# A change to a kernel

A Trainium2 kernel in raw Bass. Each change is traced through the code before it is run; then its result is given, and at the end why.

## The inputs

The reference program's inputs, by name, type and shape:

~~~text
x: float32 [8192, 64]
adj: int32 [8192, 8192]
L0_gnn_entity_embs: float32 [8192, 64]
L0_gnn_W: float32 [64, 64]
L0_gnn_a: float32 [128, 1]
L1_gnn_W: float32 [2, 64, 64]
L1_gnn_lin_w: float32 [2, 128, 32]
L1_gnn_lin_b: float32 [2, 32]
L1_gnn_attn: float32 [2, 32, 1]
L1_gnn_mlp_w: float32 [192, 64]
L1_gnn_mlp_b: float32 [64]
~~~

## The kernel

This version passes the check below. Parts that the changes do not touch are left out, as marked.

~~~python
from contextlib import ExitStack
import concourse.bass as bass
from concourse import mybir
ALU = mybir.AluOpType
ACT = mybir.ActivationFunctionType
F32 = mybir.dt.float32
BF16 = mybir.dt.bfloat16
FP8 = mybir.dt.float8e4
I32 = mybir.dt.int32
U8 = mybir.dt.uint8
U16 = mybir.dt.uint16
ONE8 = 56
AX = mybir.AxisListType.X
P = 128
N = 8192
C = 64
HID = 32
CE = C + 1
NT = N // P
BI = 512
RT = BI // P
NB = N // BI
CW = 1024
UNITS = N // CW * RT
MV = 4
MU = UNITS // MV
MT = NT // MV
NU = NB * UNITS
MR = 6
PRO = UNITS + 14
X_AT = 7
UB_AT = UNITS + 3
AFTER = 20
SS = 4
HB = 32
LV = 16
SPACE = 14
E_LOW = 22
EDGE_FLIP = 0x38383838
LEVELS = float(HB * LV - 2)
NLAYER = 3
ALPHA = 0.2
BIG = 9.0e15
EPS = 1e-5
QUAD = 4
PAIRLAG = 2
DEN = 2 * QUAD
DLAG = 3
ADDED = (0, 1, 2, 3, 4, 5)
ADDLAG = 15
DEN_ORDER = (0, 1, 2, 3, 4, 6, 5, 7)
ADDS = 6
RSTD_AT = 3
LAST_RING = 6
TS = 3 * QUAD
ES = 5
BANKS = (ES, ES + 1, ES)
AHEAD = 3
HALF = 64
ACT_TILES = ((2, 5), (), ())
ON_ACT = tuple(frozenset(j for j in range(AHEAD, NT) if j % 7 in ks) for ks in ACT_TILES)
WC = 2 * C + 2
SEQ_SETUP = 4
SEQ_START = 14
SEQ_HEAD = 12
SEQ_TAIL = (9, 5, 9)
T_EVAC = 4
T_DEN = 5
T_TURN = 8
T_A = 13
T_EXP = 15
T_B = 20
T_C = 23
T_HT = 24
T_HTE = 25
T_OUT = 27
T_OUTE = 28
T_Y = 35
T_D = 40
T_COL = 2
T_COLSUM = 4
T_COLRED = 10
T_COLTURN = 16
T_FSUM = 20
T_XOR = (29, 32, 39, 42)
T_HIST = (33, 36, 40, 43)
T_HCOPY = 45
T_FOLD = 47
T_HEAD = 51
T_HEADT = 56
T_ROWS = 57
T_UA = 63
def units_at(b):
    if b == 0:
        first, count = PRO, 2 * UNITS + AFTER - PRO
    else:
        first, count = (b + 1) * UNITS + AFTER, UNITS
    at = {}
    for k in range(count):
        if first + k < NU:
            at.setdefault(k * NT // count, []).append(first + k)
    return at
def build(nc, x, adj, ent, W0, a0, W12, lin_w, lin_b, attn, mlp_w, mlp_b, out):
    with ExitStack() as ctx:
        def sb(name, shape, dt=F32):
            return ctx.enter_context(nc.sbuf_tensor(name, shape, dt))
        def ps(name, shape, dt=F32):
            return ctx.enter_context(nc.psum_tensor(name, shape, dt))
        def sem(name):
            return ctx.enter_context(nc.semaphore(name))
        nt_d = [nc.dram_tensor(f"nt_d{m}", [NB, P, MT * BI], U8).ap() for m in range(MV)]
        u_d = nc.dram_tensor("u_d", [NLAYER, N], F32).ap()
        xy_d = nc.dram_tensor("xy_d", [2, N, 2 * C], F32).ap()
        def as_probs(a):
            return a.rearrange("p s w -> p (s w)").bitcast(F32).rearrange("p (s w) -> p s w", w=BI)
        nt = sb("nt", [P, 2, MV, MT * BI], U8)
        mi = sb("mi", [P, MR, 2 * CW], U8)
        edges = sb("edges", [P, 2, MT * BI], U8)
        stage = sb("stage", [P, SS, CW], I32)
        feat = sb("feat", [P, 2, NT, CE])
        prob = sb("prob", [P, TS, BI])
        ub = sb("ub", [P, 2, BI])
        cb = sb("cb", [P, 2, BI])
        ua = sb("ua", [P, 2, BI])
        xin = sb("xin", [P, RT, 2 * C])
        acc_s = sb("acc_s", [P, BI])
        halves = sb("halves", [P, CE])
        turnw = sb("turnw", [P, CE])
        diffs = xin[0:C, 3, :]
        g = sb("g", [P, RT, CE])
        z = sb("z", [P, RT, C])
        e = sb("e", [P, RT, C])
        hn = sb("hn", [P, RT, C])
        ht = sb("ht", [CE, BI])
        urow = sb("urow", [RT, P])
# ... lines 136 to 177 left out
        attc = sb("attc", [HID, 2, 2])
        wld = xin[0:C, 0:NLAYER, 0:C]
        ident = sb("ident", [P, P])
        identb = sb("identb", [P, P], BF16)
# ... lines 182 to 198 left out
        s_twe = sem("turning_weights_out")
        s_cs = sem("column_sums_by_strip")
        s_cse = sem("column_sums_out")
        s_ct = sem("column_sums_added")
        s_cr = sem("column_sums_reduced")
        s_colseq = sem("column_sum_steps")
        s_fs1 = sem("feature_sum_by_channel")
        s_fs1e = sem("feature_sum_by_channel_out")
        s_x0 = sem("x_landed")
        s_q0 = sem("a_spread")
        s_w0 = sem("w0row_done")
        s_w0e = sem("w0row_out")
        s_prep = sem("prep_steps")
        s_pt = sem("prep_turned")
        s_pte = sem("prep_turned_out")
        s_one = sem("ones_column_set")
        s_feat0 = sem("entity_features_landed")
        s_ust = sem("u_rows_stored")
        s_fsum = sem("feature_sum_done")
        s_fsume = sem("feature_sum_out")
        s_start = sem("layer_start_done")
        s_stage = [sem(f"adjacency_landed{i}") for i in range(SS)]
        s_mask = sem("mask_unit_made")
        s_turn = [sem(f"mask_turned{i}") for i in range(2 * MV)]
        s_xor = sem("edges_made")
        s_oneh = sem("levels_on_columns")
        s_cols = sem("score_columns_made")
        s_hist = sem("edges_counted")
        s_hse = sem("counts_out")
        s_fold = sem("counts_turned")
        s_mload = [sem(f"mask_loaded{i}") for i in range(2 * MV)]
        s_mst = [sem(f"mask_stored{i}") for i in range(2 * MV)]
        s_ub = [sem("ub_landed0"), sem("ub_landed1")]
        s_xin = sem("xin_landed")
        s_prime = sem("banks_primed")
        s_fill = sem("scores_started_by_dve")
        s_filla = sem("scores_started_by_act")
        s_z = sem("scores_masked")
        s_p = sem("probs_done")
        s_main = sem("probs_used")
        s_den = sem("probs_in_denominators")
        s_two = [sem(f"probs_added_by_two{i}") for i in range(ADDS)]
        s_setup = sem("setup_steps")
        s_startseq = sem("layer_start_steps")
        s_colm = sem("v_bounds_by_partition")
        s_cmt = sem("v_bounds_turned")
        s_dg = sem("v_bounds_on_diagonal")
        s_cms = sem("v_bounds_spread")
        s_headseq = sem("head_steps")
        s_tailseq = [sem(f"tail_steps{l}") for l in range(NLAYER)]
        s_split = sem("maxima_split")
        s_mt = sem("maxima_turned")
        s_mte = sem("maxima_rows_out")
        s_cb = sem("maxima_spread")
        s_cbe = sem("maxima_spread_out")
        s_ua = sem("ua_done")
        s_acce = sem("sums_out")
        s_dene = sem("denominators_out")
        s_gt = sem("sums_turned")
        s_ga = sem("tail_a_done")
        s_ex = sem("tail_exp_done")
        s_mom = sem("variance_done")
        s_rstd = sem("rstd_done")
        s_h = sem("features_done")
        s_htt = sem("features_turned")
        s_hte = sem("features_columns_out")
        s_om = sem("next_products")
        s_oe = sem("next_products_out")
        s_y = sem("output_sums_done")
        s_x1 = sem("x1_stored")
        s_mom2 = sem("last_variance_done")
        s_rstd2 = sem("last_rstd_done")
        s_fin = sem("result_done")
        s_out = sem("result_stored")
        def blk(l, b):
            return l * NB + b
        def tile(l, b, j):
            return (l * NB + b) * NT + j
        def half_block(buf, m, j):
            g, o = divmod(j, 2)
            v = buf.rearrange("p (g i o) -> p g o i", g=MT // 2, o=2)
            return v[:, g, o, :].bitcast(FP8)
        spare = stage[:, :, :].rearrange("p s w -> p (s w)").bitcast(U8).rearrange("p (e w) -> p e w", w=MT * BI)
        def edge_place(l, b, m):
            if l > 0 and b == 0 and m >= 2:
                return spare[:, m - 2, :]
            return edges[:, m % 2, :]
        def landed(l, b, m):
            if l == 0:
                return s_turn[b % 2 * MV + m], 16 * RT * (b // 2 + 1)
            return s_mload[b % 2 * MV + m], 16 * ((l - 1) * (NB // 2) + b // 2 + 1)
        def places(b, j):
            n = (b * NT + j) // QUAD % LAST_RING
            buf = (prob[:, :, :], prob[:, :, :], prob[:, :, :], as_probs(mi[:, 0:QUAD, :]),
                   as_probs(stage[:, :, :]), as_probs(stage[:, :, :]))[n]
            return buf, (0, QUAD, 2 * QUAD, 0, 0, QUAD)[n] + j % QUAD
        def weights(l, b, j):
            if l < 2:
                return prob[:, tile(l, b, j) % TS, :]
            buf, o = places(b, j)
            return buf[:, o, :]
        def added(b, g, h):
            n = 2 * (b * len(ADDED) + ADDED.index(g)) + h
            return s_two[n % ADDS], 16 * (n // ADDS + 1)
        def den_done(b, g):
            return dens(2, b, DEN_ORDER.index(g) + 1)
        def bank(l, j):
            n = j % BANKS[l]
            return den[:, :] if n == ES else eps[:, n, :]
        def freed(l, b, j):
            if j >= BANKS[l]:
                return tile(l, b, j) - BANKS[l] + 1
            k = l if b else l - 1
            last = max(i for i in range(NT) if i % BANKS[k] == j % BANKS[k])
            return tile(l, b, last) - NT + 1
        def den_blocks(l, b):
            return b if l == 0 else (l - 1) * NB + b
        def pairs(l, b, n):
            return (l * NB + b) * (NT // 2) + n
        def dens(l, b, n):
            return den_blocks(l, b) * (NT // DEN) + n
        def started(l, b, j, on_act):
            def some(k, n):
                return sum((i in ON_ACT[k]) == on_act for i in range(n))
            return NB * sum(some(k, NT) for k in range(l)) + b * some(l, NT) + some(l, j + 1)
        def ub_count(l, b, par):
            in_layer = 16 * ((b - par) // 2 + 1)
            return 16 * l * (NB // 2) + in_layer
        def blocks(body):
            for b in range(NB):
                body(b, b % 2, b < NB - 1, b > 0)
# ... lines 330 to 334 left out
        def _(sp):
            n_w = 0
            def w_load(dst, src):
                sp.dma_start(dst, src).then_inc(s_w, 16)
            def adj_load(h):
                b, u = divmod(h, UNITS)
                m, r, c = u // MU, u % MU // 2, u % 2
                if h >= SS:
                    sp.wait_ge(s_mask, h - SS + 1)
                sp.dma_start(stage[:, h % SS, :], adj_v[b, 2 * m + c, r]).then_inc(s_stage[h % SS], 16)
# ... lines 345 to 361 left out
            def ub_load(l, b, par):
                if not (l == 0 and b < 2):
                    sp.wait_ge(s_z, tile(l, b - 1, 0))
                sp.dma_start(ub[:, par, :], u_d[l:l + 1, bass.ds(b * BI, BI)].broadcast_to([P, BI])).then_inc(
                    s_ub[par], 16)
            def xin_load(l, b):
                sp.dma_start(xin[:, :, :], xy_v[l - 1, b]).then_inc(s_xin, 16)
            def xin_free(l, b):
                if b == 0 and l == 2:
                    return
                if l < 2:
                    sp.wait_ge(s_x1, 16 * blk(l, b))
                else:
                    sp.wait_ge(s_mom2, b)
            def turn(h):
                b, u = divmod(h, UNITS)
                par, m, r = b % 2, u // MU, u % MU // 2
                sp.wait_ge(s_mask, h + 1)
                if b >= 2 and r == 0:
                    sp.wait_ge(s_z, tile(0, b - 2, (m + 1) * MT))
                    sp.wait_ge(s_mst[par * MV + m], 16 * (b // 2))
                if (b, m, r) == (1, 0, 0):
                    sp.wait_ge(s_prep, 4)
                dst = nt[:, par, m, :].bitcast(U16).rearrange("p (g i) -> p g i", g=MT // 2)
                sp.dma_start_transpose(dst[:, :, r * P:(r + 1) * P],
                                       mi[:, h // 2 % MR, :].bitcast(U16)).then_inc(s_turn[par * MV + m], 16)
            def unit(h):
                if h + SS < NU:
                    adj_load(h + SS)
                if h % 2 == 1:
                    turn(h)
                if h % MU == 3 and h > MU:
                    store(h // MU - 1)
            def store(n):
                b, m = divmod(n, MV)
                par = b % 2
                sp.wait_ge(s_turn[par * MV + m], 16 * RT * (b // 2 + 1))
                sp.dma_start(nt_d[m][b], nt[:, par, m, :]).then_inc(s_mst[par * MV + m], 16)
            def mask_load(l, b, m):
                if b >= 2:
                    sp.wait_ge(s_z, tile(l, b - 2, (m + 1) * MT))
                sp.dma_start(nt[:, b % 2, m, :], nt_d[m][b]).then_inc(s_mload[b % 2 * MV + m], 16)
# ... lines 404 to 410 left out
            for l in range(NLAYER):
# ... lines 412 to 416 left out
                def body(b, par, head, tail):
# ... lines 418 to 420 left out
                    if l == 0:
                        ub_at = min((t for t in units_at(b) if t >= 10), default=NT)
                        for t, hs_ in sorted(units_at(b).items()):
                            if t == ub_at:
# ... lines 425 to 452 left out
        def _(pool):
# ... lines 454 to 470 left out
            def tail(l, b):
                if l == 0:
                    pool.wait_ge(s_mom, blk(l, b) + 1)
                    nc.gpsimd.tensor_tensor(rstd[:, :], mom2[:, :], half[:, :], ALU.pow).then_inc(s_rstd, 1)
                if l < 2:
                    pool.wait_ge(s_oe, 4 * blk(l, b) + 4)
                    nc.gpsimd.dma_start(u_d[l + 1, bass.ds(b * BI, BI)].rearrange("(r p) -> r p", p=P),
                                        urow[:, :]).then_inc(s_ust, 16)
                    pool.wait_ge(s_y, blk(l, b) + 1)
                    nc.gpsimd.dma_start(xy_v[l, b], xin[:, :, :]).then_inc(s_x1, 16)
            def last_rstd(b):
                pool.wait_ge(s_mom2, b + 1)
                nc.gpsimd.tensor_tensor(rstd[:, :], mom2[:, :], half[:, :], ALU.pow).then_inc(s_rstd2, 1)
            def result(b):
                pool.wait_ge(s_fin, b + 1)
                nc.gpsimd.dma_start(out_v[b], pj[:, :, :]).then_inc(s_out, 16)
            def add_probs(b, g):
                for h in range(2):
                    pool.wait_ge(s_main, pairs(2, b, 4 * g + 2 * h + 2))
                    buf, o = places(b, DEN * g + QUAD * h)
                    nc.gpsimd.dma_start(buf[:, o:o + 2, :], buf[:, o + 2:o + 4, :], accum_op=ALU.add).then_inc(
                        added(b, g, h)[0], 16)
            for l in range(2):
                for b in range(NB):
                    tail(l, b)
            for b in range(NB):
                for g in range(NT // DEN):
                    if g == RSTD_AT and b > 0:
                        last_rstd(b - 1)
                    if g in ADDED:
                        add_probs(b, g)
                    if g == RSTD_AT and b > 0:
                        result(b - 1)
            last_rstd(NB - 1)
            result(NB - 1)
        @block.scalar
        def _(act):
            for l in range(NLAYER):
                act.wait_ge(s_wt, l + 1)
                nc.scalar.activation(wt[:, l, 0:C], misc[0:C, 0:C], ACT.Copy).then_inc(s_wte, 1)
            for l in range(1, NLAYER):
                act.wait_ge(s_wuv, l)
                nc.scalar.activation(wcat[:, l - 1, C:C + 2], misc[0:CE, 0:2], ACT.Copy).then_inc(s_wcat, 1)
            act.wait_ge(s_tw, 1)
            nc.scalar.activation(turnw[:, 0:C], misc[:, 0:C], ACT.Copy).then_inc(s_twe, 1)
            act.wait_ge(s_w0, 1)
            nc.scalar.activation(w0row[:, :, :], misc[:, 0:2 * C].rearrange("p (s c) -> p s c", s=2),
                                 ACT.Copy).then_inc(s_w0e, 1)
            act.wait_ge(s_pt, 1)
            nc.scalar.activation(urow0, misc[0:NT, 0:P], ACT.Copy).then_inc(s_pte, 1)
            def start_scores(l, b, j, par):
                if not (l == 0 and b == 0 and j < ES):
                    act.wait_ge(s_p, freed(l, b, j))
                elif j == min(ON_ACT[l]):
                    act.wait_ge(s_prime, 1)
                if j == min(ON_ACT[l]):
                    act.wait_ge(s_ub[par], ub_count(l, b, par))
                nc.scalar.activation(bank(l, j), ub[:, par, :], ACT.Relu, bias=v8col[:, j:j + 1],
                                     scale=1.0 - ALPHA).then_inc(s_filla, 1)
            def probs(l, b, j):
                if l == 2 and j % DEN == 0:
                    ahead = LAST_RING * QUAD
                    if b == 0 and j == 0:
                        act.wait_ge(s_main, pairs(2, 0, 0))
                    elif b or j >= ahead:
                        c, i = divmod(b * NT + j - ahead, NT)
                        act.wait_ge(s_den, den_done(c, i // DEN))
                if l < 2 and tile(l, b, j) >= TS and j % 2 == 0:
                    old, i = divmod(tile(l, b, j) - TS, NT)
                    ol, ob = divmod(old, NB)
                    if ol == 1:
                        act.wait_ge(s_main, pairs(ol, ob, i // 2 + 1))
                    else:
                        act.wait_ge(s_den, dens(ol, ob, i // DEN + 1))
                act.wait_ge(s_z, tile(l, b, j) + 1)
                nc.scalar.activation(weights(l, b, j), bank(l, j), ACT.Exp,
                                     bias=v2col[:, j:j + 1]).then_inc(s_p, 1)
            def sums_out(l, b, par):
                act.wait_ge(s_main, pairs(l, b, NT // 2))
                nc.scalar.activation(acc_s[:, :], acc[:, :], ACT.Copy).then_inc(s_acce, 1)
            def denominators_out(l, b):
                act.wait_ge(s_den, dens(l, b, NT // DEN))
                nc.scalar.activation(den_s[:, :], den[:, :], ACT.Copy).then_inc(s_dene, 1)
            def tail_exp(l, b):
                act.wait_ge(s_ga, blk(l, b) + 1)
                nc.scalar.activation(e[:, :, :], e[:, :, :], ACT.Exp).then_inc(s_ex, 1)
            def columns_out(l, b):
                act.wait_ge(s_htt, blk(l, b) + 1)
                nc.scalar.activation(ht[0:C, :], misc[0:C, :], ACT.Copy).then_inc(s_hte, 1)
            def products_out(l, b, i):
                act.wait_ge(s_om, 4 * blk(l, b) + i + 1)
                if i < 2:
                    v = misc[:, 0:2 * WC].rearrange("p (r w) -> p r w", w=WC)
                    if l < 2:
                        d = (l + 1) % 2
                        if l == 0:
                            nc.scalar.activation(feat[:, d, bass.ds(b * RT + 2 * i, 2), 0:C - 1],
                                                 hn[:, 2 * i:2 * i + 2, 0:C - 1], ACT.Copy)
                        else:
                            nc.scalar.activation(feat[:, d, bass.ds(b * RT + 2 * i, 2), 0:C], v[:, :, 0:C], ACT.Copy)
                        nc.scalar.activation(vucol[:, d, :, bass.ds(b * RT + 2 * i, 2)].rearrange("p s r -> p r s"),
                                             v[:, :, C:C + 2], ACT.Copy)
                    if i == 0:
                        if l == 2 and not (b == 0):
                            act.wait_ge(s_out, 16 * b)
                        elif not (b == 0 and l == 0):
                            act.wait_ge(s_y, blk(l, b))
                    nc.scalar.activation(pj[:, 2 * i:2 * i + 2, :], v[:, :, C + 2:WC], ACT.Copy).then_inc(
                        s_oe, 3 if l == 2 and i == 1 else 1)
                elif l < 2:
                    act.wait_ge(s_ust, 16 + 16 * blk(l, b))
                    nc.scalar.activation(urow[:, :], misc[0:RT, 0:P], ACT.Copy).then_inc(s_oe, 2)
            def counts_out(l, b):
                act.wait_ge(s_hist, MV * (blk(l, b) + 1))
                nc.scalar.activation(hs[:, :], misc[:, :], ACT.Copy).then_inc(s_hse, 1)
            def maxima_out(l, b, par):
                act.wait_ge(s_mt, blk(l, b) + 1)
                nc.scalar.activation(mrow[0:3, par, :], miscb[0:3, 0:BI], ACT.Copy).then_inc(s_mte, 1)
            def rows_out(l, b, par):
                act.wait_ge(s_cb, blk(l, b) + 1)
                nc.scalar.activation(cb[:, par, :], misc[:, :], ACT.Copy).then_inc(s_cbe, 1)
            def tail_step(l, b, par, t):
                if t == T_EVAC:
                    sums_out(l, b, par)
                if t == T_DEN and l != 1:
                    denominators_out(l, b)
                if t == T_EXP:
                    tail_exp(l, b)
                if t == T_HTE:
                    columns_out(l, b)
                for i in range(3 if l < 2 else 2):
                    if t == T_OUTE + 2 * i:
                        products_out(l, b, i)
            for l in range(NLAYER):
                counts_out(l, 0)
                maxima_out(l, 0, 0)
                rows_out(l, 0, 0)
                def body(b, par, head, tail):
                    for t in range(NT):
                        if t > 0:
                            probs(l, b, t - 1)
                        elif tail:
                            probs(l, b - 1, NT - 1)
                        if t + AHEAD in ON_ACT[l]:
                            start_scores(l, b, t + AHEAD, par)
                        if tail:
                            tail_step(l, b - 1, 1 - par, t)
                        if b == 0 and t == T_COL:
                            act.wait_ge(s_cs, l + 1)
                            nc.scalar.activation(acc_s[:, :], misc[:, :], ACT.Copy).then_inc(s_cse, 1)
                        if b == 0 and l == 1 and t == T_FSUM:
                            act.wait_ge(s_fs1, 1)
                            nc.scalar.activation(acc_s[0:C, 0:P], misc[:, :][0:C, 0:P], ACT.Copy).then_inc(s_fs1e, 1)
                        if b == 0 and l == 1 and t == T_FSUM + 4:
                            act.wait_ge(s_fsum, 1)
                            nc.scalar.activation(fsum[:, :], misc[:, :][:, 0:CE], ACT.Copy).then_inc(s_fsume, 1)
                        if head and t == T_HCOPY:
                            counts_out(l, b + 1)
# ... lines 629 to 637 left out
        def _(pe):
# ... lines 639 to 667 left out
            def wait_started(l, b, j):
                on_act = j in ON_ACT[l]
                pe.wait_ge(s_filla if on_act else s_fill, started(l, b, j, on_act))
            def mask_cols(l, j, head, tail):
                first = j // 2 * 2 - 1
                whole = []
                if tail:
                    whole += [T_TURN, T_HT, T_OUT, T_OUT + 2] + [T_OUT + 4] * (l < 2)
                else:
                    whole += [T_COLSUM] + [T_COLTURN, T_FSUM + 2] * (l == 1)
                if head:
                    whole += [T_FOLD, T_HEADT, T_ROWS]
                return P if any(first <= t < first + 2 for t in whole) else HALF
            def mask_scores(l, b, j, par, cols):
                on_act = j in ON_ACT[l]
# ... lines 683 to 693 left out
            def count_edges(l, b, m):
                n = MV * blk(l, b) + m
                pe.wait_ge(s_xor, n + 1)
                for k in range(MT // 4):
                    for s in range(4):
                        j = 4 * k + s
                        mm = nc.tensor.matmul(misc[s * HB:(s + 1) * HB, :], oneh[:, m * MT + j, :],
                                              half_block(edge_place(l, b, m), m, j), start=(m == 0 and k == 0),
                                              stop=(m == MV - 1 and k == MT // 4 - 1), skip_group_check=True,
                                              tile_position=(0, s * HB))
                mm.then_inc(s_hist, 1)
            def turn_counts(l, b):
                pe.wait_ge(s_hse, blk(l, b) + 1)
                for r in range(RT):
                    mm = nc.tensor.matmul(misc[:, r * HB:(r + 1) * HB], hs[:, r * P:(r + 1) * P], fold[:, :],
                                          start=True, stop=True)
                mm.then_inc(s_fold, 1)
            def column_sums(l):
                for n in range(2):
                    for s in range(4):
                        j = 8 * (4 * n + s)
                        mm = nc.tensor.matmul(misc[:, :][s * 32:(s + 1) * 32, :], ones[:, 0:32],
                                              feat[:, l % 2, j:j + 8, 0:C], start=(n == 0), stop=(n == 1))
                mm.then_inc(s_cs, 1)
            def main(l, b, k):
                for i in range(2):
                    j = 2 * k + i
                    h = C * i
                    pe.wait_ge(s_p, tile(l, b, j) + 1)
                    if j == 0 and not (l == 0 and b == 0):
                        pe.wait_ge(s_acce, blk(l, b))
                    mm = nc.tensor.matmul(acc[h:h + C, :], feat[:, l % 2, j, 0:C], weights(l, b, j),
                                          start=(k == 0), stop=(k == NT // 2 - 1))
                return mm
            def denominators(l, b, k):
                if k == 0 and not (l == 0 and b == 0):
                    pe.wait_ge(s_dene, den_blocks(l, b))
                for i in range(QUAD):
                    mm = nc.tensor.matmul(den[32 * i:32 * i + 32, :], ones[:, 0:32], weights(l, b, QUAD * k + i),
                                          start=(k == 0), stop=(k == NT // QUAD - 1))
                return mm
            def eight_probs(b, g):
                if g == DEN_ORDER[0]:
                    pe.wait_ge(s_dene, den_blocks(2, b))
                if g in ADDED:
                    for h in range(2):
                        pe.wait_ge(*added(b, g, h))
                rounds = ((0, 1, 4, 5),) if g in ADDED else ((0, 1, 2, 3), (4, 5, 6, 7))
                for n, tiles in enumerate(rounds):
                    for i, j in enumerate(tiles):
# ... lines 744 to 747 left out
            def two_quads(l, b, g):
                denominators(l, b, 2 * g)
                denominators(l, b, 2 * g + 1).then_inc(s_den, 1)
            def bounds(l):
                pe.wait_ge(s_colm, l + 1)
                nc.tensor.transpose(misc[0:2, 0:P], cm[:, :], ident[:, :]).then_inc(s_cmt, 1)
                pe.wait_ge(s_dg, l + 1)
                nc.tensor.matmul(misc[:, 0:2], ones[0:2, :], dg[:, :], start=True, stop=True).then_inc(s_cms, 1)
                pe.wait_ge(s_startseq, SEQ_START * l + 2)
# ... lines 757 to 761 left out
            def turn_maxima(l, b):
                pe.wait_ge(s_split, blk(l, b) + 1)
                for r in range(RT):
                    mm = nc.tensor.transpose(miscb[0:3, r * P:(r + 1) * P], parts[:, r, 0:3], identb[:, :])
                mm.then_inc(s_mt, 1)
            def spread_maxima(l, b, par):
                pe.wait_ge(s_mte, blk(l, b) + 1)
                nc.tensor.matmul(misc[:, :], onesb[:, :], mrow[:, par, :], start=True, stop=True).then_inc(s_cb, 1)
            def tail_step(l, b, t):
# ... lines 771 to 784 left out
                if t == T_HT:
                    for r in range(RT):
                        mm = nc.tensor.transpose(misc[0:C, r * P:(r + 1) * P], hn[:, r, :], ident[:, :])
                    mm.then_inc(s_htt, 1)
                for i in range(2):
                    if t == T_OUT + 2 * i:
                        if i == 0:
                            pe.wait_ge(s_hte, blk(l, b) + 1)
                            if not (l == 0 and b == 0):
                                pe.wait_ge(s_oe, 4 * blk(l, b))
                        else:
                            pe.wait_ge(s_oe, 4 * blk(l, b) + 1)
                        for r in range(2):
                            w = C if l == 0 else 0
                            mm = nc.tensor.matmul(misc[:, r * WC + w:(r + 1) * WC],
                                                  ht[:, (2 * i + r) * P:(2 * i + r + 1) * P], wcat[:, l, w:WC],
                                                  start=True, stop=True)
                        mm.then_inc(s_om, 3 if l == 2 and i == 1 else 1)
                if t == T_OUT + 4 and l < 2:
                    pe.wait_ge(s_oe, 4 * blk(l, b) + 2)
                    nc.tensor.transpose(misc[0:RT, 0:P], vucol[:, (l + 1) % 2, 1, bass.ds(b * RT, RT)],
                                        ident[:, :]).then_inc(s_om, 2)
            for l in range(NLAYER):
                if l == 0:
                    pe.wait_ge(s_feat0, 16)
                else:
                    pe.wait_ge(s_oe, 4 * blk(l, 0))
                    bounds(l)
# ... lines 813 to 818 left out
                def body(b, par, head, tail):
                    for t in range(NT):
# ... lines 821 to 824 left out
                        if t % 2 == 1:
# ... lines 826 to 828 left out
                            elif tail:
                                main(l, b - 1, NT // 2 + k).then_inc(s_main, 1)
                        for g in DEN_ORDER if l == 2 else ():
                            at = DEN * (g + 1) + (ADDLAG if g in ADDED else DLAG)
                            if t == at:
                                eight_probs(b, g)
# ... lines 835 to 859 left out
                        if head and t == T_HIST[0]:
                            if tail:
                                pe.wait_ge(s_oe, 4 * blk(l, b))
                            else:
                                pe.wait_ge(s_fsume, l + 1)
                        for m in range(MV if head else 0):
                            if t == T_HIST[m]:
                                count_edges(l, b + 1, m)
# ... lines 868 to 876 left out
                if l == 0:
                    two_quads(l, NB - 1, NT // DEN - 1)
                for g in DEN_ORDER if l == 2 else ():
                    if DEN * (g + 1) + (ADDLAG if g in ADDED else DLAG) >= NT:
                        eight_probs(NB - 1, g)
                for t in range(NT):
# ... lines 883 to 886 left out
        def _(dve):
            dv = nc.vector
            def step(ins, seq, n):
                ins.then_inc(seq, 1)
                dve.wait_ge(seq, n)
            def make_mask(h):
                b, u = divmod(h, UNITS)
                n, c = h // MU, u % 2
                dve.wait_ge(s_stage[h % SS], 16 * (h // SS + 1))
                if u % MU == 0 and n >= 2:
                    s, count = landed(0, (n - 2) // MV, (n - 2) % MV)
                    dve.wait_ge(s, count)
                out = mi[:, h // 2 % MR, c * CW:(c + 1) * CW].rearrange("q (g p o) -> q g o p", p=P, o=2)
                src = stage[:, h % SS, :].rearrange("q (g o p) -> q g o p", p=P, o=2)
                dv.tensor_scalar(out, src, 0, ONE8, ALU.is_le, ALU.mult).then_inc(s_mask, 1)
            for h in range(SS):
                make_mask(h)
            dve.wait_ge(s_w, 16 * 14)
            for l in range(2):
                for s in range(2):
                    dv.tensor_tensor_reduce(out=acc_s[0:C, (2 * l + s) * HID:(2 * l + s + 1) * HID], in0=lin[:, l, s, :], in1=att[:, l, :], scale=1.0,
                                            scalar=0.0, op0=ALU.mult, op1=ALU.add,
                                            accum_out=q[:, l + 1, 1 - s:2 - s]).then_inc(s_setup, 1)
            dve.wait_ge(s_zero, 15)
            dve.wait_ge(s_const, 6)
            for h in range(2):
                ins = dv.tensor_scalar(diffs[:, h * C:(h + 1) * C], ident[0:C, 0:C], ident[0:C, C - 1:C], None,
                                       ALU.subtract)
            ins.then_inc(s_sp, 1)
            dv.tensor_tensor(turnw[:, C:CE], ident[:, C - 1:C], ident[:, P - 1:P], ALU.add).then_inc(s_sp, 1)
            for s in range(2):
                ins = dv.tensor_scalar(q0[:, s, :], ones[0:C, :], q[:, 0, s:s + 1], None, ALU.mult)
            ins.then_inc(s_q0, 1)
            def make_edges(l, b, m):
                n = MV * blk(l, b) + m
                s, count = landed(l, b, m)
                dve.wait_ge(s, count)
                if l > 0 and b == 0 and m >= 2:
                    dve.wait_ge(s_mask, NU)
                elif n >= 2:
                    dve.wait_ge(s_hist, n - 1)
                dv.tensor_scalar(edge_place(l, b, m).bitcast(I32), nt[:, b % 2, m, :].bitcast(I32), EDGE_FLIP, None,
                                 ALU.bitwise_xor).then_inc(s_xor, 1)
            def head(l, b, par, part):
                at = blk(l, b) * SEQ_HEAD
                if part == 0:
                    row_maxima(l, b, par, at)
                if part == 1:
                    split_first(l, b, at)
                if part == 2:
                    split_rest(at)
            def row_maxima(l, b, par, at):
                dve.wait_ge(s_fold, blk(l, b) + 1)
                u = vucol[:, l % 2, 1, bass.ds(b * RT, RT)]
                counts = misc[:, 0:RT * HB].bitcast(I32).rearrange("p (r k) -> p r k", k=HB)
                base = kstep[:, :].rearrange("p (o k) -> p o k", o=1).broadcast_to([P, RT, HB])
                step(dv.tensor_scalar(he[:, :, :], counts, 23, None, ALU.logical_shift_right), s_headseq, at + 1)
                step(dv.scalar_tensor_tensor(hx[:, :, :], he[:, :, :], 0, base, ALU.is_gt, ALU.mult), s_headseq, at + 2)
                step(dv.tensor_tensor(hx[:, :, :], hx[:, :, :], he[:, :, :], ALU.add), s_headseq, at + 3)
                step(dv.tensor_reduce(kmax[:, :], hx[:, :, :], AX, ALU.max), s_headseq, at + 4)
                dv.tensor_scalar(emp[:, par, :], kmax[:, :], 0.5, None, ALU.is_le)
                step(dv.tensor_scalar(vm[:, :], kmax[:, :], gst[:, 5:6], gst[:, 7:8], ALU.mult, ALU.add),
                     s_headseq, at + 5)
                step(dv.scalar_tensor_tensor(ns[:, :], vm[:, :], gst[:, 6:7], u, ALU.max, ALU.add),
                     s_headseq, at + 6)
                step(dv.scalar_tensor_tensor(nm[:, :], ns[:, :], ALPHA, ns[:, :], ALU.mult, ALU.max),
                     s_headseq, at + 7)
                step(dv.scalar_tensor_tensor(nm[:, :], u, ALPHA, nm[:, :], ALU.mult, ALU.subtract),
                     s_headseq, at + 8)
            def split_first(l, b, at):
                if not (l == 0 and b == 0):
                    dve.wait_ge(s_mt, blk(l, b))
                step(dv.tensor_copy(parts[:, :, 0], nm[:, :]), s_headseq, at + 9)
                step(dv.tensor_tensor(r1[:, :], nm[:, :], parts[:, :, 0], ALU.subtract), s_headseq, at + 10)
            def split_rest(at):
                step(dv.tensor_copy(parts[:, :, 1], r1[:, :]), s_headseq, at + 11)
                step(dv.tensor_tensor(nm[:, :], r1[:, :], parts[:, :, 1], ALU.subtract), s_headseq, at + 12)
                dv.tensor_copy(parts[:, :, 2], nm[:, :]).then_inc(s_split, 1)
            def spread(a):
                return a.rearrange("p (r o) -> p r o", o=1).broadcast_to([P, RT, C])
            def row_sums_to_means(src, seq, at):
                step(dv.tensor_reduce(mom[:, :], src, AX, ALU.add), seq, at + 1)
                dv.tensor_scalar(mom[:, :], mom[:, :], 1.0 / C, None, ALU.mult).then_inc(seq, 1)
            def variances(src):
                for r in range(RT):
                    ins = dv.tensor_tensor_reduce(out=z[:, r, :], in0=src[:, r, :], in1=src[:, r, :], scale=1.0 / C,
                                                  scalar=EPS, op0=ALU.mult, op1=ALU.add, accum_out=mom2[:, r:r + 1])
                return ins
            def tail_aggregate(l, b, par):
                seq, at = s_tailseq[l], b * SEQ_TAIL[l]
                dve.wait_ge(s_gt, blk(l, b) + 1)
                dve.wait_ge(s_fsume, l + 1)
                for r in range(RT):
                    ins = dv.scalar_tensor_tensor(g[:, r, :], fsum[:, :], emp[:, par, r:r + 1],
                                                  misc[:, r * CE:(r + 1) * CE], ALU.mult, ALU.add)
                step(ins, seq, at + 1)
                dv.reciprocal(rden[:, :], g[:, :, C]).then_inc(seq, 1)
            def x_rows(b):
                return feat[:, 1, b * RT:(b + 1) * RT, 0:C]
            def tail_elu(l, b):
                seq, at = s_tailseq[l], b * SEQ_TAIL[l]
                dve.wait_ge(seq, at + 2)
                step(dv.tensor_tensor(z[:, :, :], g[:, :, 0:C], spread(rden[:, :]), ALU.mult), seq, at + 3)
                if l == 0:
                    step(dv.tensor_tensor(z[:, :, :], z[:, :, :], x_rows(b), ALU.add), seq, at + 4)
                else:
                    dve.wait_ge(s_xin, 16 * (blk(l, b) - NB + 1))
                if not (l == 0 and b == 0):
                    dve.wait_ge(s_htt, blk(l, b))
                dv.tensor_scalar(hn[:, :, :], z[:, :, :], 0.0, -1.0, ALU.max, ALU.add)
                dv.tensor_scalar(e[:, :, :], z[:, :, :], 0.0, None, ALU.min).then_inc(s_ga, 1)
            def tail_features(l, b):
                seq, at = s_tailseq[l], b * SEQ_TAIL[l] + (4 if l == 0 else 3)
                dve.wait_ge(s_ex, blk(l, b) + 1)
                step(dv.tensor_tensor(hn[:, :, :], hn[:, :, :], e[:, :, :], ALU.add), seq, at + 1)
                if l == 0:
                    step(dv.tensor_tensor(hn[:, :, :], hn[:, :, :], x_rows(b), ALU.add), seq, at + 2)
                    row_sums_to_means(hn[:, :, :], seq, at + 2)
                else:
                    step(dv.tensor_scalar(z[:, :, :], xin[:, :, 0:C], ALPHA, None, ALU.mult), seq, at + 2)
                    dv.scalar_tensor_tensor(hn[:, :, :], hn[:, :, :], 1.0 - ALPHA, z[:, :, :], ALU.mult,
                                            ALU.add).then_inc(s_h, 1)
            def tail_centre(b):
                dve.wait_ge(s_tailseq[0], b * SEQ_TAIL[0] + 8)
                step(dv.tensor_tensor(hn[:, :, :], hn[:, :, :], spread(mom[:, :]), ALU.subtract), s_tailseq[0],
                     b * SEQ_TAIL[0] + 9)
                variances(hn).then_inc(s_mom, 1)
            def tail_norm(b):
                dve.wait_ge(s_rstd, b + 1)
                dv.tensor_tensor(hn[:, :, :], hn[:, :, :], spread(rstd[:, :]), ALU.mult).then_inc(s_h, 1)
            def tail_output(l, b):
                dve.wait_ge(s_oe, 4 * blk(l, b) + 2)
                yb = xin[:, :, C:2 * C]
                if l == 0:
                    dve.wait_ge(s_h, blk(l, b) + 1)
                    if b > 0:
                        dve.wait_ge(s_x1, 16 * b)
                    dv.tensor_copy(xin[:, :, 0:C], hn[:, :, :])
                    dv.tensor_tensor(yb, hn[:, :, :], pj[:, :, :], ALU.add).then_inc(s_y, 1)
                elif l == 1:
                    dv.tensor_tensor(yb, yb, pj[:, :, :], ALU.add).then_inc(s_y, 1)
                else:
                    seq, at = s_tailseq[l], b * SEQ_TAIL[l] + 5
                    step(dv.tensor_tensor(pj[:, :, :], yb, pj[:, :, :], ALU.add), seq, at + 1)
                    row_sums_to_means(pj[:, :, :], seq, at + 1)
                    dve.wait_ge(seq, at + 3)
                    step(dv.tensor_tensor(pj[:, :, :], pj[:, :, :], spread(mom[:, :]), ALU.subtract), seq, at + 4)
                    variances(pj).then_inc(s_mom2, 1)
            def tail_result(b):
                dve.wait_ge(s_rstd2, b + 1)
                dv.tensor_tensor(pj[:, :, :], pj[:, :, :], spread(rstd[:, :]), ALU.mult).then_inc(s_fin, 1)
            def column_sums(l):
                dve.wait_ge(s_ct, l + 1)
                step(dv.tensor_reduce(fsum[:, 0:C], misc[:, :].rearrange("p (t c) -> p c t", c=C), AX, ALU.add),
                     s_colseq, l + 1)
                dv.memset(fsum[:, C:CE], float(N))
                dv.tensor_scalar(fsum[:, 0:C], fsum[:, 0:C], 1.0 / 32, None, ALU.mult).then_inc(
                    s_cr if l == 1 else s_fsume, 1)
            def tail_step(l, b, par, t):
                if t == T_A:
                    tail_aggregate(l, b, par)
                if t == T_A + 1:
                    tail_elu(l, b)
                if t == T_B:
                    tail_features(l, b)
                if t == T_B + 1 and l == 0:
                    tail_centre(b)
                if t == T_C and l == 0:
                    tail_norm(b)
                if t == T_Y:
                    tail_output(l, b)
                if t == T_D and l == 2:
                    tail_result(b)
            def start_scores(l, b, j, par):
                if not (l == 0 and b == 0 and j < ES):
                    dve.wait_ge(s_p, freed(l, b, j))
                    if (l, b, j) == (1, 0, ES):
                        dve.wait_ge(s_dene, NB)
                elif j == 0:
                    dve.wait_ge(s_prime, 1)
                dv.scalar_tensor_tensor(bank(l, j), ua[:, par, :], v8col[:, j:j + 1], cb[:, par, :],
                                        ALU.add, ALU.max).then_inc(s_fill, 1)
            def add_u(l, b, par):
                dve.wait_ge(s_cbe, blk(l, b) + 1)
                dve.wait_ge(s_ub[par], ub_count(l, b, par))
                dv.scalar_tensor_tensor(ua[:, par, :], ub[:, par, :], 1.0 - ALPHA, cb[:, par, :], ALU.mult,
                                        ALU.add).then_inc(s_ua, 1)
            node_scratch = nt[:, 1, 0:2, :].rearrange("p m w -> p (m w)").bitcast(F32).rearrange(
                "p (t c) -> p t c", c=C)
            def node_products(s):
                w = w0row[:, s, :].rearrange("p (o c) -> p o c", o=1).broadcast_to([P, NT, C])
                step(dv.tensor_tensor(node_scratch, feat[:, s, :, 0:C], w, ALU.mult), s_prep, 2 * s + 1)
            def node_sums(s):
                step(dv.tensor_reduce(vucol[:, 0, s, :], node_scratch, AX, ALU.add), s_prep, 2 * s + 2)
            def bounds(l):
                at = SEQ_START * l
                v = vucol[:, l % 2, 0, :]
                dv.tensor_reduce(cm[:, 0:1], v, AX, ALU.max)
                dv.tensor_reduce(cm[:, 1:2], v, AX, ALU.min, negate=True).then_inc(s_colm, 1)
                dve.wait_ge(s_cmt, l + 1)
                step(dv.tensor_reduce(cr[:, :], misc[0:2, 0:P], AX, ALU.max), s_startseq, at + 1)
                dv.tensor_scalar(dg[:, :], ident[0:2, 0:2], cr[:, :], None, ALU.mult).then_inc(s_dg, 1)
                dve.wait_ge(s_cms, l + 1)
                step(dv.tensor_copy(gst[:, 0:2], misc[:, 0:2]), s_startseq, at + 2)
                step(dv.tensor_tensor(gst[:, 2:3], gst[:, 0:1], gst[:, 1:2], ALU.add), s_startseq, at + 3)
                step(dv.tensor_scalar(gst[:, 2:3], gst[:, 2:3], 1.001, 1e-30, ALU.mult, ALU.add), s_startseq, at + 4)
                step(dv.reciprocal(gst[:, 3:4], gst[:, 2:3]), s_startseq, at + 5)
                dv.tensor_scalar(gst[:, 6:7], gst[:, 1:2], -1.0, None, ALU.mult)
                dv.tensor_scalar(gst[:, 5:6], gst[:, 2:3], 1.0 / (LEVELS * SPACE), None, ALU.mult)
                step(dv.tensor_scalar(gst[:, 4:5], gst[:, 3:4], LEVELS, None, ALU.mult), s_startseq, at + 6)
                step(dv.scalar_tensor_tensor(gst[:, 7:8], gst[:, 5:6], -1.0 * (E_LOW - SPACE), gst[:, 6:7], ALU.mult,
                                             ALU.add), s_startseq, at + 7)
            def levels(l):
                at = SEQ_START * l
                v = vucol[:, l % 2, 0, :]
                def over(a, pat):
                    return a.rearrange(pat, o=1).broadcast_to([P, MT, HB])
                step(dv.tensor_scalar(ni[:, :], v, gst[:, 6:7], gst[:, 4:5], ALU.subtract, ALU.mult),
                     s_startseq, at + 8)
                dv.tensor_scalar(kk[:, :], ni[:, :], 4, None, ALU.arith_shift_right)
                step(dv.tensor_scalar(ww[:, :], ni[:, :], LV - 1, None, ALU.bitwise_and), s_startseq, at + 9)
                step(dv.tensor_scalar(ww[:, :], ww[:, :], SPACE, E_LOW, ALU.mult, ALU.add), s_startseq, at + 10)
                dv.tensor_scalar(ww[:, :], ww[:, :], 23, None, ALU.logical_shift_left)
                for m in range(MV):
                    q = slice(m * MT, (m + 1) * MT)
# ... lines 1112 to 1114 left out
                    dv.tensor_tensor(oneh[:, q, :], oneh[:, q, :], over(ww[:, q].bitcast(F32), "p (t o) -> p t o"),
                                     ALU.mult).then_inc(s_oneh, 1)
                dv.tensor_scalar(v8col[:, :], v, 1.0 - ALPHA, None, ALU.mult)
                dv.tensor_scalar(v2col[:, :], v, ALPHA, None, ALU.mult).then_inc(s_cols, 1)
                dve.wait_ge(s_cols, l + 1)
            def masks(first, end):
                for h in range(first, end):
                    make_mask(h)
            for l in range(NLAYER):
                if l == 0:
                    dve.wait_ge(s_const, 6)
                    dv.tensor_reduce(fold[:, :], ident[:, :].rearrange("p (s k) -> p k s", k=HB), AX, ALU.add)
                    dv.tensor_scalar(kstep[:, :], iota[:, :], LV * SPACE, None, ALU.mult)
                    masks(SS, 8)
                    dve.wait_ge(s_w0e, 1)
# ... lines 1130 to 1155 left out
                    add_u(0, 0, 0)
                else:
                    dve.wait_ge(s_oe, 4 * blk(l, 0))
                    if l == 1:
# ... lines 1160 to 1193 left out
_INS = ["x", "adj", "L0_gnn_entity_embs", "L0_gnn_W", "L0_gnn_a", "L1_gnn_W", "L1_gnn_lin_w", "L1_gnn_lin_b",
        "L1_gnn_attn", "L1_gnn_mlp_w", "L1_gnn_mlp_b"]
def kernel(**inputs):
# ... lines 1197 to 1202 left out
    for name in _INS:
        a = _np.ascontiguousarray(inputs[name])
        arrays[f"in_{name}_dram"] = a
        args.append(nc.dram_tensor(f"in_{name}_dram", a.shape, _mybir.dt.from_np(a.dtype), kind="ExternalInput").ap())
    args.append(nc.dram_tensor("out_0_dram", (N, C), F32, kind="ExternalOutput").ap())
# ... lines 1208 to 1211 left out
~~~

## The check

Each version is built for the chip and then run in the instruction-level simulator with its race detector on. The run must end, and the outputs must be finite and agree with the reference within bounds. A version can fail by a data race, a semaphore race, a deadlock, NaN or inf, wrong values, a read of memory that it has not written, or a refusal by the build. The simulator fills memory that was never written with NaN and refuses most reads of bytes that still belong to an earlier tile.

## Change 1, to the kernel above

~~~diff
--- before.py
+++ after.py
@@ -63,7 +63,7 @@
 SEQ_SETUP = 4
 SEQ_START = 14
 SEQ_HEAD = 12
-SEQ_TAIL = (9, 5, 9)
+SEQ_TAIL = (9, 4, 8)
 T_EVAC = 4
 T_DEN = 5
 T_TURN = 8
@@ -256,6 +256,8 @@
         s_dene = sem("denominators_out")
         s_gt = sem("sums_turned")
         s_ga = sem("tail_a_done")
+        s_neg = sem("negative_parts_made")
+        s_x0a = sem("rows_scaled")
         s_ex = sem("tail_exp_done")
         s_mom = sem("variance_done")
         s_rstd = sem("rstd_done")
@@ -553,7 +555,13 @@
                 nc.scalar.activation(den_s[:, :], den[:, :], ACT.Copy).then_inc(s_dene, 1)
             def tail_exp(l, b):
                 act.wait_ge(s_ga, blk(l, b) + 1)
-                nc.scalar.activation(e[:, :, :], e[:, :, :], ACT.Exp).then_inc(s_ex, 1)
+                if l == 0:
+                    nc.scalar.activation(e[:, :, :], e[:, :, :], ACT.Exp).then_inc(s_ex, 1)
+                    return
+                nc.scalar.activation(e[:, :, :], z[:, :, :], ACT.Relu, scale=-1.0).then_inc(s_neg, 1)
+                act.wait_ge(s_neg, blk(l, b) - NB + 1)
+                nc.scalar.activation(e[:, :, :], e[:, :, :], ACT.Exp, scale=-1.0).then_inc(s_ex, 1)
+                nc.scalar.activation(z[:, :, :], xin[:, :, 0:C], ACT.Copy, scale=ALPHA).then_inc(s_x0a, 1)
             def columns_out(l, b):
                 act.wait_ge(s_htt, blk(l, b) + 1)
                 nc.scalar.activation(ht[0:C, :], misc[0:C, :], ACT.Copy).then_inc(s_hte, 1)
@@ -993,8 +1001,11 @@
                     dve.wait_ge(s_xin, 16 * (blk(l, b) - NB + 1))
                 if not (l == 0 and b == 0):
                     dve.wait_ge(s_htt, blk(l, b))
-                dv.tensor_scalar(hn[:, :, :], z[:, :, :], 0.0, -1.0, ALU.max, ALU.add)
-                dv.tensor_scalar(e[:, :, :], z[:, :, :], 0.0, None, ALU.min).then_inc(s_ga, 1)
+                if l == 0:
+                    dv.tensor_scalar(hn[:, :, :], z[:, :, :], 0.0, -1.0, ALU.max, ALU.add)
+                    dv.tensor_scalar(e[:, :, :], z[:, :, :], 0.0, None, ALU.min).then_inc(s_ga, 1)
+                else:
+                    dv.tensor_scalar(hn[:, :, :], z[:, :, :], 0.0, -1.0, ALU.max, ALU.add).then_inc(s_ga, 1)
             def tail_features(l, b):
                 seq, at = s_tailseq[l], b * SEQ_TAIL[l] + (4 if l == 0 else 3)
                 dve.wait_ge(s_ex, blk(l, b) + 1)
@@ -1003,7 +1014,7 @@
                     step(dv.tensor_tensor(hn[:, :, :], hn[:, :, :], x_rows(b), ALU.add), seq, at + 2)
                     row_sums_to_means(hn[:, :, :], seq, at + 2)
                 else:
-                    step(dv.tensor_scalar(z[:, :, :], xin[:, :, 0:C], ALPHA, None, ALU.mult), seq, at + 2)
+                    dve.wait_ge(s_x0a, blk(l, b) - NB + 1)
                     dv.scalar_tensor_tensor(hn[:, :, :], hn[:, :, :], 1.0 - ALPHA, z[:, :, :], ALU.mult,
                                             ALU.add).then_inc(s_h, 1)
             def tail_centre(b):
@@ -1026,7 +1037,7 @@
                 elif l == 1:
                     dv.tensor_tensor(yb, yb, pj[:, :, :], ALU.add).then_inc(s_y, 1)
                 else:
-                    seq, at = s_tailseq[l], b * SEQ_TAIL[l] + 5
+                    seq, at = s_tailseq[l], b * SEQ_TAIL[l] + 4
                     step(dv.tensor_tensor(pj[:, :, :], yb, pj[:, :, :], ALU.add), seq, at + 1)
                     row_sums_to_means(pj[:, :, :], seq, at + 1)
                     dve.wait_ge(seq, at + 3)
~~~

### Trace

1. Hunks in order.
- `SEQ_TAIL` goes from (9, 5, 9) to (9, 4, 8), so the per-block strides on `s_tailseq[1]` and `s_tailseq[2]` change.
- Two semaphores are added, `s_neg` and `s_x0a`.
- `tail_exp` for l >= 1 becomes three activations: Relu(-z) into `e`, Exp(-e) in place, and a Copy of ALPHA*`xin[:, :, 0:C]` into `z`.
- `tail_elu` for l >= 1 drops the DVE write of `e`, and `s_ga` moves to the `hn` instruction.
- `tail_features` for l >= 1 replaces the DVE step that wrote `z` by a wait on `s_x0a`.
- `tail_output` for l = 2 starts its count at +4 instead of +5.

2. Count on `s_tailseq[1]`. The aggregate's `step(ins, seq, at + 1)` gives 1, and the `reciprocal` `.then_inc(seq, 1)` gives 2. The wait `at + 2` is met. The `z` step gives 3. In `tail_features`, `at = b * SEQ_TAIL[l] + 3`, and the `hn` add gives 4. Nothing else increments it for l = 1, since `tail_output` there uses `s_y` alone. Four per block: block 0 ends at 4, block 1 waits for 5, 6, 7, 8, and block 15 runs from 61 to 64. This agrees with the new 4.

3. Count on `s_tailseq[2]`. It makes 4 as above. Then `tail_output` has base b*8+4: the pj step gives 5, the `row_sums_to_means` reduce 6, the scale 7, `dve.wait_ge(seq, at + 3)` asks 7, and the subtraction gives 8. Block 0 ends at 8, block 1 ends at 16 and block 15 at 128. For l = 0 the aggregate and elu give 4, features add 5, 6, 7, 8, and centre gives 9, as before. All three constants hold.

4. Count on `s_neg`. The only increment is the Relu, once per block of l = 1 and l = 2. The wait is `blk(l, b) - NB + 1` with NB = 16: (1,0) asks 1, (1,15) asks 16, (2,0) asks 17, (2,15) asks 32. The Relu just in front gives exactly that number. Producer and waiter are on the same queue, so the next increment is issued only after the wait has passed, and no other increment can meet it.

5. Count on `s_x0a`. The Copy gives one per block, and DVE asks 1, ..., 32 in the same order. Can increment n+1 arrive before DVE's wait for n? ACT's next Copy stands behind `act.wait_ge(s_ga, blk(l, b) + 1)`, and DVE issues that `s_ga` instruction in the next block, after its own wait for n. The wait is unambiguous.

6. `z` read by the Relu: has it landed? DVE writes `z` with `step(dv.tensor_tensor(z..., spread(rden)...), seq, at + 3)`, which waits for its completion. The `hn` instruction with `s_ga` comes later, and ACT waits for `s_ga`. For (1,0) the value is blk + 1 = 17, with 16 increments from layer 0. Each block still makes one `s_ga` increment, so the 17th is this block's. The read is ordered.

7. `z` overwritten by the Copy on ACT. Two readers could still be at work. DVE's `hn = max(z, 0) - 1` carries `s_ga` itself, so it is complete. ACT's Relu is complete by `act.wait_ge(s_neg, ...)`. The Exp between them touches only `e`. Does an older access remain? The previous block's `scalar_tensor_tensor` read `z` and incremented `s_h`; DVE later waits `s_htt` at blk(l, b), and the PE transposes behind `s_htt` consume that `hn`. For l = 2 `variances(pj)` also wrote `z`. Its last instruction raises `s_mom2`, which Pool needs for `s_rstd2`, and `tail_result` waits for that before the next elu. For (1,0), layer 0's `variances(hn)` lies behind `s_mom`, then `s_rstd`. The Trainium skill calls the VectorE queue strict FIFO, and the last-of-four signal in each variance loop covers the earlier three. No stray writer remains.

8. `z` read back on DVE. `dve.wait_ge(s_x0a, blk - NB + 1)` stands right in front of the `scalar_tensor_tensor` reading `z`, and the increment is attached to the producing Copy. The later DVE writes of `z` (the l = 2 variances, or the next elu) come after that wait, so they are ordered behind ACT's write.

9. `xin` is newly read on ACT, which has no wait on `s_xin`. Does anything bring the landing? In `tail_elu` the `else` branch does `dve.wait_ge(s_xin, 16 * (blk(l, b) - NB + 1))` before the `hn` instruction that raises `s_ga`: 16 for (1,0), 272 for (2,0). ACT waits for that `s_ga`, so the landing is carried over.

10. `xin` overwritten while ACT reads it? For l = 1, DVE writes only columns C to 2C in `tail_output`. A new load needs `s_x1` at 16*blk, which follows Pool's store, which follows `s_y`, which DVE raises after its wait on `s_x0a`. For l = 2, `xin_free` waits `s_mom2` >= b, also raised after that wait. `xin_free(2, 0)` returns at once and its caller is partly left out; the ACT read is nevertheless before the same `s_y` that the stores need, so the change adds nothing beyond what DVE's own old read required.

11. `e`. Who wrote and read it earlier? The previous block's `hn + e` is a `step` with a completion wait, before this block's `s_ga`, so the Relu's overwrite is ordered. For (1,0) the same step in layer 0 serves. The Relu to Exp read-after-write and write-after-write on ACT go through `s_neg`. DVE reads `e` only after `s_ex`, which hangs on the Exp; the Relu's intermediate content is not visible to it.

12. `hn`. The first write is signalled by `s_ga`; DVE's in-place add comes after `s_ex`, which depends on `s_ga`, so the read-after-write on DVE is closed. The removed step supplied a completion wait only for `z`; the `hn` add keeps its own step before the final instruction.

13. Cycles. ACT's `tail_exp` is at t = 15, DVE's elu at t = 14 and features at t = 20. ACT's new wait is for its own instruction just issued, and the Copy needs nothing further. DVE's `s_x0a` wait comes after its `s_ex` wait and depends on an instruction ACT issues immediately behind. The last block's tail call is in left-out lines, but the same `tail_exp` function serves both the old and new signals.

14. Values. relu(-z) = -min(z, 0), so Exp with scale -1.0 gives exp(min(z, 0)), at most 1. `hn` becomes max(z, 0) - 1 + that, the ELU. The Copy gives ALPHA*x0, then 0.8*hn + z as before. A scale and functions Relu, Exp and Copy are ordinary ACTIVATE forms; the Trainium skill gives `func(scale * in + bias)` and puts Relu and Copy in every table set. All operands are fp32 in SBUF, [128, 4, 64], and Copy on a strided `xin` half has matching shape. A Relu with scale and an Exp without bias already occur.

15. No buffer grows, and two more semaphores leave the declared total below the 256 on the core, of which some are reserved. The riskiest new access is ACT's overwrite of `z` after two readers on two engines; it is closed by `s_ga` on the `hn` instruction together with `act.wait_ge(s_neg, ...)`. The next riskiest, ACT's `xin` read, is closed through DVE's `s_xin` wait. No fault is found, and the forecast is a pass.

Verdict before the run: it passes the check (chance of passing: 91 in 100).

### Result

The version passed the check.

## Why change 1 passed

A near version failed with a data race:

~~~text
RaceCondition: Single-core race (core 0)
READ(hn) without proper synchronization with prior op WRITE(hn) which is DVE instruction #2005, but this READ is only synchronized with DVE instructions through #2004.
Prior Instruction I-38079 : DVE TensorScalarPtr out=[dt.float32@hn_set:[[256, 128], [1, 256]]] in=[dt.float32@z_set:[[256, 128], [1, 256]], 0, -1] op0=AluOpType.max reverse0=False op1=AluOpType.add reverse1=False apply_transpose=False is_tensor_scalar_addr=False is_scalar_tensor_tensor=False is_tensor_tensor_scan=False negate_second_output=False 
[cut]
~~~

From that version to this one:

~~~diff
--- before.py
+++ after.py
@@ -1003,6 +1003,6 @@
                     dve.wait_ge(s_htt, blk(l, b))
                 if l == 0:
+                    dv.tensor_scalar(hn[:, :, :], z[:, :, :], 0.0, -1.0, ALU.max, ALU.add)
                     dv.tensor_scalar(e[:, :, :], z[:, :, :], 0.0, None, ALU.min).then_inc(s_ga, 1)
-                    dv.tensor_scalar(hn[:, :, :], z[:, :, :], 0.0, -1.0, ALU.max, ALU.add)
                 else:
                     dv.tensor_scalar(hn[:, :, :], z[:, :, :], 0.0, -1.0, ALU.max, ALU.add).then_inc(s_ga, 1)
~~~

The easiest place to break is the first write of `hn` in `tail_elu`, which DVE later reads in `tail_features` after `dve.wait_ge(s_ex, ...)`. That wait reaches back through ACT's Exp to `s_ga`, so `s_ga` must also cover the `hn` write.

For l >= 1 the increment sits on the `hn` instruction itself. For l == 0 `hn` is written first and the following `e` instruction carries `.then_inc(s_ga, 1)`. An increment on a later DVE compute instruction covers the earlier one.

For l == 0 the near version issued `e` with `s_ga` first and `hn` after it, unsignalled. The message fits: the prior write is DVE #2005, a `max` with 0 then `add` of -1 from `z`, and the read is synchronized only through #2004. The reader is cut; it is likely the `hn` + `e` add. The rule, that a same-engine read on DVE is not ordered after its producer by program order alone, comes from the message and also from the Trainium skill's VectorE page.

The new ACT accesses hold too. `act.wait_ge(s_neg, ...)` orders the Relu before the in-place Exp and before the Copy into `z`. `s_ga` orders DVE's read of `z` and carries the `s_xin` wait. `s_x0a` orders the read back. The counts 4 and 8 match the removed step. Chip behaviour: not run.

The trace in hindsight. The forecast was right. Steps 2 and 3 settle the counts, steps 4 to 11 the new ACT accesses, and step 12 the decisive `hn` chain. Step 12 has a gap: it follows `hn` only where `s_ga` sits on the `hn` write, and does not examine l == 0, where the write is covered by its place before the signalled `e` instruction. That order is what the near version lacked. Step 7 relied on PE's wait before its transposes, step 10 on the caller of `xin_free`, and step 13 on the last block's tail call, all left out. The pass settles those doubts for the simulator's checks only.

To carry over. When a completion increment moves between neighbouring DVE instructions or their order changes, check that every result later reached through that semaphore is written at or before the instruction that carries it, in each branch.
